# Rework of the feature-interaction pipeline: aligned pair transposes with in-place and swapped copies, four transpose banks, whole chunks split by parity between two copy engines, and transposes issued ahead across blocks

A Trainium2 kernel in raw Bass, reviewed for correctness before it was run.

## The reference

~~~python
import numpy as np
import jax
import jax.numpy as jnp
def _softmax(x, axis=-1):
    return jax.nn.softmax(x, axis=axis)
def _gelu(x):
    return jax.nn.gelu(x, approximate=True)
def _silu(x):
    return jax.nn.silu(x)
def _sigmoid(x):
    return jax.nn.sigmoid(x)
def _layernorm(x, axis=-1, eps=1e-05):
    m = jnp.mean(x, axis=axis, keepdims=True)
    v = jnp.var(x, axis=axis, keepdims=True)
    return (x - m) / jnp.sqrt(v + eps)
def _scatter_add(tgt, idx, src, axis=0):
    return tgt.at[idx].add(src)
def _segment_sum(src, seg, n):
    return jax.ops.segment_sum(src, seg, n)
kernel_name = 'mk_rec_standalone_d1_rec_r8_f1486a'
def setup_inputs(seed: int=0):
    np.random.seed(seed)
    _w = jnp.asarray
    def _rec_inputs():
        import jax
        import jax.numpy as jnp
        _rk = jax.random.key(seed)
        r_feature = -0.0002422 + 0.999987 * jax.random.normal(jax.random.fold_in(_rk, 1), (2048, 200, 64), jnp.float32)
        return r_feature
    r_feature = _rec_inputs()
    def _L0_rec_setup():
        import jax, jax.numpy as jnp
        import numpy as np
        B, F, E = (256, 200, 64)
        key = jax.random.key(seed)
        k1, k2 = jax.random.split(key)
        feature = jax.random.normal(k1, (B, F, E), dtype=jnp.float32)
        weight = 0.01 * jax.random.normal(k2, (F, E, E), dtype=jnp.float32)
        return {'feature': feature, 'weight': weight}
    _L0_rec_all = _L0_rec_setup()
    _L0_rec_in = {k: v for k, v in _L0_rec_all.items() if k in ('weight',)}
    del _L0_rec_all
    return {'r_feature': r_feature, 'L0_rec_weight': _L0_rec_in['weight']}
def reference(r_feature, L0_rec_weight):
    import jax
    import jax.numpy as jnp
    def _L0_rec_ref(feature, weight):
        import jax, jax.numpy as jnp
        import numpy as np
        B, F, E = (256, 200, 64)
        bilinear = jnp.einsum('bie,ied->bid', feature, weight)
        out = jnp.einsum('bid,bjd->bij', bilinear, feature)
        return out
    y = _L0_rec_ref(r_feature, L0_rec_weight)
    return y
_drawn_inputs = setup_inputs
def setup_inputs(seed=0):
    import zlib
    import numpy as np
    out = dict(_drawn_inputs(seed))
    spreads = {}
    factors = {}
    for name, (base, spread) in spreads.items():
        noise = np.random.default_rng([zlib.crc32(name.encode()), seed]).standard_normal(out[name].shape)
        drawn = base * np.exp(spread * noise) if base else spread * noise
        out[name] = jnp.asarray(drawn.astype(out[name].dtype))
    for name, factor in factors.items():
        out[name] = (out[name] * factor).astype(out[name].dtype)
    return out
~~~

## The kernel before

This version passed the check below.

~~~python
from contextlib import ExitStack
import concourse.bass as bass
from concourse import mybir
from concourse.alu_op_type import AluOpType as ALU
F32 = mybir.dt.float32
def feature_interaction(nc, feature, weight, out):
    B, F, E = feature.shape
    NB = 128
    BLOCKS = B // NB
    FH = F // 2
    BANK = 512
    WB = BANK // NB
    CF = 2 * WB
    CHUNKS = F // CF
    COPIES = CHUNKS + 1
    XSLOTS = 3
    PB = 2
    PAIRS = NB // PB
    SETS = 4
    BL_SET = 2
    OSLOTS = 5
    FA = FH // 16 * 16
    WPARTS = 4
    WF = FH // WPARTS
    assert 2 * E == 128 and F % CF == 0 and B % NB == 0 and FH % WPARTS == 0
    assert PB * F <= BANK and PAIRS % SETS == 0 and CHUNKS % 2 == 1
    feature_v = feature.rearrange("b f e -> b (f e)")
    weight_v = weight.rearrange("(m h) e d -> h e m d", h=2)
    out_v = out.rearrange("b (m h) j -> m b (h j)", h=2)
    ctx = ExitStack()
    with ctx:
        def sbuf(name, shape):
            return ctx.enter_context(nc.sbuf_tensor(name, shape, F32))
        def sem(name):
            return ctx.enter_context(nc.semaphore(name))
        w = sbuf("w", [128, FH, 128])
        ident = sbuf("ident", [128, 128])
        x = sbuf("x", [128, 1 + XSLOTS * CF, E])
        ft = sbuf("ft", [128, NB, F + 1])
        bl = sbuf("bl", [128, NB, FH])
        staging = sbuf("staging", [FH, OSLOTS, PB, 2, F])
        ps = [ctx.enter_context(nc.psum_tensor(f"ps{q}", [128, 2, BANK], F32)) for q in range(SETS)]
        w_zeroed = sem("w_zeroed")
        w_loaded = [sem(f"w_loaded{i}") for i in range(WPARTS)]
        x_loaded = [sem(f"x_loaded{i}") for i in range(XSLOTS)]
        x_zeroed = sem("x_zeroed")
        ident_zero = sem("ident_zero")
        ident_ready = sem("ident_ready")
        transposed = sem("transposed")
        ft_low = sem("ft_low")
        ft_high = sem("ft_high")
        bilinear_done = sem("bilinear_done")
        bl_stored = sem("bl_stored")
        scores_done = sem("scores_done")
        staged_even = sem("staged_even")
        staged_odd = sem("staged_odd")
        out_written = [sem(f"out_written{i}") for i in range(OSLOTS)]
        block = ctx.enter_context(nc.Block())
        def uses(total, slots, slot):
            return (total - slot + slots - 1) // slots
        def blocks(engine, body):
            body(0)
            with engine.Fori(1, BLOCKS) as n:
                body(n)
        def wait_count(engine, semaphore, count):
            if not (isinstance(count, int) and count == 0):
                engine.wait_ge(semaphore, count)
        @block.sync
        def _(sp):
            def load_x(n, k):
                slot = k % XSLOTS
                if k >= XSLOTS:
                    sp.wait_ge(transposed, n * COPIES + k - XSLOTS + 2)
                elif not isinstance(n, int):
                    sp.wait_ge(transposed, n * COPIES)
                before = 1 if slot == 0 and k > 0 else 0
                place = 1 + CF * slot
                sp.dma_start(x[:, place - before:place + CF, :],
                             feature_v[bass.ds(n * NB, NB), E * (CF * k - before):E * CF * (k + 1)]
                             ).then_inc(x_loaded[slot], 16)
            def store(n, s):
                sp.wait_ge(staged_odd if s % 2 else staged_even, n * (PAIRS // 2) + s // 2 + 1)
                for a, b in ((0, FA), (FA, FH)):
                    sp.dma_start(out_v[a:b, bass.ds(n * NB + PB * s, PB), :], staging[a:b, s % OSLOTS]
                                 ).then_inc(out_written[s % OSLOTS], 16)
            def body(n, last=False):
                for k in range(XSLOTS, CHUNKS):
                    load_x(n, k)
                if not last:
                    for k in range(XSLOTS):
                        load_x(n + 1, k)
                for s in range(PAIRS):
                    store(n, s)
            for k in range(XSLOTS):
                load_x(0, k)
            for part in range(WPARTS):
                for h in range(2):
                    sp.dma_start(w[64 * h:64 * h + 64, WF * part:WF * (part + 1), 64 * h:64 * h + 64],
                                 weight_v[h, :, WF * part:WF * (part + 1), :]
                                 ).then_inc(w_loaded[part], 16)
            with sp.Fori(0, BLOCKS - 1) as n:
                body(n)
            body(BLOCKS - 1, last=True)
            for slot in range(OSLOTS):
                sp.wait_ge(out_written[slot], 32 * BLOCKS * uses(PAIRS, OSLOTS, slot))
        @block.gpsimd
        def _(pool):
            nc.gpsimd.memset(ident[:], 0.0).then_inc(ident_zero, 1)
            pool.wait_ge(ident_zero, 1)
            nc.gpsimd.affine_select(out=ident[:], in_=ident[:], compare_op=ALU.not_equal, fill=1.0,
                                    base=0, pattern=[[-1, 128]], channel_multiplier=1
                                    ).then_inc(ident_ready, 1)
            pool.wait_ge(ident_ready, 1)
            for part in range(WPARTS):
                for h in range(2):
                    if part + h:
                        pool.wait_ge(w_zeroed, 2 * part + h)
                    nc.gpsimd.memset(w[64 * h:64 * h + 64, WF * part:WF * (part + 1),
                                       64 * (1 - h):64 * (1 - h) + 64], 0.0).then_inc(w_zeroed, 1)
        @block.tensor
        def _(pe):
            def transposes(n, k):
                if k < CHUNKS:
                    pe.wait_ge(x_loaded[k % XSLOTS],
                               16 * (n * uses(CHUNKS, XSLOTS, k % XSLOTS) + k // XSLOTS + 1))
                if k >= 2:
                    pe.wait_ge(ft_low, n * COPIES + k - 1)
                    pe.wait_ge(ft_high, n * CHUNKS + k - 1)
                else:
                    wait_count(pe, staged_odd if k else staged_even, n * (PAIRS // 2))
                for c in range(CF if k < CHUNKS else 1):
                    place = CF * (k % XSLOTS) + c
                    if k == CHUNKS:
                        place = CF * ((k - 1) % XSLOTS + 1)
                    last = nc.tensor.transpose(ps[k % 2][:, c // WB, NB * (c % WB):NB * (c % WB + 1)],
                                               x[:, place:place + 2, :], ident[:])
                last.then_inc(transposed, 1)
            def bilinear(n, k):
                pe.wait_ge(ft_low, n * COPIES + k + 1)
                pe.wait_ge(ft_high, n * CHUNKS + k + 1)
                if k >= 2:
                    pe.wait_ge(bl_stored, n * CHUNKS + k - 1)
                elif k == 0:
                    wait_count(pe, staged_odd if BL_SET % 2 else staged_even, n * (PAIRS // 2))
                for c in range(WB):
                    m = WB * k + c
                    if isinstance(n, int) and n == 0 and m % WF == 0:
                        pe.wait_ge(w_loaded[m // WF], 32)
                        pe.wait_ge(w_zeroed, 2 * (m // WF + 1))
                    last = nc.tensor.matmul(ps[BL_SET][:, k % 2, NB * c:NB * (c + 1)], w[:, m, :],
                                            ft[:, :, 2 * m + 1], start=True, stop=True)
                last.then_inc(bilinear_done, 1)
            def scores(n, s):
                if s == 0:
                    pe.wait_ge(ft_low, (n + 1) * COPIES)
                    pe.wait_ge(bl_stored, (n + 1) * CHUNKS)
                if s >= SETS:
                    pe.wait_ge(staged_odd if s % 2 else staged_even,
                               n * (PAIRS // 2) + (s - SETS) // 2 + 1)
                elif s == SETS - 1:
                    wait_count(pe, staged_odd if s % 2 else staged_even, n * (PAIRS // 2))
                for b in range(PB):
                    for h in range(2):
                        last = nc.tensor.matmul(ps[s % SETS][0:FH, h, F * b:F * (b + 1)],
                                                bl[64 * h:64 * h + 64, PB * s + b, :],
                                                ft[64 * h:64 * h + 64, PB * s + b, 1 - h:1 - h + F],
                                                start=True, stop=True)
                last.then_inc(scores_done, 1)
            def body(n):
                transposes(n, 0)
                for k in range(CHUNKS):
                    transposes(n, k + 1)
                    bilinear(n, k)
                for s in range(PAIRS):
                    scores(n, s)
            pe.wait_ge(ident_ready, 1)
            pe.wait_ge(x_zeroed, 1)
            blocks(pe, body)
        def copy_to_ft(engine, copy, stored, n, k, bank):
            engine.wait_ge(transposed, n * COPIES + k + 1)
            windows = WB if k < CHUNKS else 1
            at = CF * k + WB * bank
            copy(ft[:, :, at:at + windows],
                 ps[k % 2][:, bank, 0:NB * windows].rearrange("p (c b) -> p b c", b=NB)
                 ).then_inc(stored, 1)
        def stage_pair(engine, copy, staged, n, s):
            slot = s % OSLOTS
            engine.wait_ge(scores_done, n * PAIRS + s + 1)
            wait_count(engine, out_written[slot], 32 * (n * uses(PAIRS, OSLOTS, slot) + s // OSLOTS))
            copy(staging[:, slot, :, :, :].rearrange("p b h j -> p h b j"),
                 ps[s % SETS][0:FH, :, 0:PB * F].rearrange("p h (b j) -> p h b j", j=F)
                 ).then_inc(staged, 1)
        @block.vector
        def _(dve):
            def body(n):
                for k in range(COPIES):
                    copy_to_ft(dve, nc.vector.tensor_copy, ft_low, n, k, 0)
                for s in range(0, PAIRS, 2):
                    stage_pair(dve, nc.vector.tensor_copy, staged_even, n, s)
            nc.vector.memset(x[:, 0, :], 0.0).then_inc(x_zeroed, 1)
            blocks(dve, body)
        @block.scalar
        def _(act):
            def copy_to_bl(n, k):
                act.wait_ge(bilinear_done, n * CHUNKS + k + 1)
                nc.scalar.copy(bl[:, :, WB * k:WB * (k + 1)],
                               ps[BL_SET][:, k % 2, :].rearrange("p (c b) -> p b c", b=NB)
                               ).then_inc(bl_stored, 1)
            def body(n):
                copy_to_ft(act, nc.scalar.copy, ft_high, n, 0, 1)
                for k in range(1, CHUNKS):
                    copy_to_ft(act, nc.scalar.copy, ft_high, n, k, 1)
                    copy_to_bl(n, k - 1)
                copy_to_bl(n, CHUNKS - 1)
                for s in range(1, PAIRS, 2):
                    stage_pair(act, nc.scalar.copy, staged_odd, n, s)
            blocks(act, body)
def kernel(r_feature, L0_rec_weight):
    import numpy as np
    import concourse.bacc as bacc
    from concourse.bass_utils import run_bass_kernel_spmd
    nc = bacc.Bacc("TRN2", target_bir_lowering=False, num_devices=1, dynamic_dma_scratch_size=512)
    feature = np.ascontiguousarray(r_feature)
    weight = np.ascontiguousarray(L0_rec_weight)
    B, F, _ = feature.shape
    feature_dram = nc.dram_tensor("feature_dram", feature.shape, F32, kind="ExternalInput").ap()
    weight_dram = nc.dram_tensor("weight_dram", weight.shape, F32, kind="ExternalInput").ap()
    out_dram = nc.dram_tensor("out_dram", (B, F, F), F32, kind="ExternalOutput").ap()
    feature_interaction(nc, feature_dram, weight_dram, out_dram)
    done = run_bass_kernel_spmd(nc, [{"feature_dram": feature, "weight_dram": weight}], core_ids=[0])
    return done.results[0]["out_dram"]
~~~

## The change

The kernel now transposes each feature pair once instead of transposing every overlapping window. It builds the second parity of `ft` with two partition-swapping copies out of the same PSUM bank. Vector takes the even chunks and pairs and Scalar the odd ones, each with its own semaphores. Transposes run two chunks ahead, and the next block's first two are issued around the current block's scores. The weight load is cut into ten parts interleaved with the first block's feature loads.

~~~diff
--- before.py
+++ after.py
@@ -11,20 +11,19 @@
     BANK = 512
     WB = BANK // NB
     CF = 2 * WB
     CHUNKS = F // CF
-    COPIES = CHUNKS + 1
-    XSLOTS = 3
+    AHEAD = 2
+    XSLOTS = 4
     PB = 2
     PAIRS = NB // PB
-    SETS = 4
-    BL_SET = 2
-    OSLOTS = 5
+    SETS = 3
+    OSLOTS = 4
     FA = FH // 16 * 16
-    WPARTS = 4
+    WPARTS = 10
     WF = FH // WPARTS
     assert 2 * E == 128 and F % CF == 0 and B % NB == 0 and FH % WPARTS == 0
-    assert PB * F <= BANK and PAIRS % SETS == 0 and CHUNKS % 2 == 1
+    assert PB * F <= BANK and PAIRS % OSLOTS == 0 and PAIRS % SETS == 1 and CHUNKS % 4 == 1
     feature_v = feature.rearrange("b f e -> b (f e)")
     weight_v = weight.rearrange("(m h) e d -> h e m d", h=2)
     out_v = out.rearrange("b (m h) j -> m b (h j)", h=2)
     ctx = ExitStack()
@@ -34,76 +33,87 @@
         def sem(name):
             return ctx.enter_context(nc.semaphore(name))
         w = sbuf("w", [128, FH, 128])
         ident = sbuf("ident", [128, 128])
-        x = sbuf("x", [128, 1 + XSLOTS * CF, E])
+        x = sbuf("x", [128, XSLOTS, CF * E])
         ft = sbuf("ft", [128, NB, F + 1])
         bl = sbuf("bl", [128, NB, FH])
         staging = sbuf("staging", [FH, OSLOTS, PB, 2, F])
-        ps = [ctx.enter_context(nc.psum_tensor(f"ps{q}", [128, 2, BANK], F32)) for q in range(SETS)]
+        ps = [ctx.enter_context(nc.psum_tensor(f"ps{q}", [128, 2, BANK], F32)) for q in range(4)]
+        transpose_bank = [ps[3][:, 0, :], ps[3][:, 1, :], ps[2][:, 0, :], ps[2][:, 1, :]]
+        bilinear_bank = [ps[1][:, 0, :], ps[1][:, 1, :]]
         w_zeroed = sem("w_zeroed")
         w_loaded = [sem(f"w_loaded{i}") for i in range(WPARTS)]
         x_loaded = [sem(f"x_loaded{i}") for i in range(XSLOTS)]
-        x_zeroed = sem("x_zeroed")
         ident_zero = sem("ident_zero")
         ident_ready = sem("ident_ready")
         transposed = sem("transposed")
-        ft_low = sem("ft_low")
-        ft_high = sem("ft_high")
+        in_place = [sem("in_place_even"), sem("in_place_odd")]
+        swapped = [sem("swapped_even"), sem("swapped_odd")]
         bilinear_done = sem("bilinear_done")
-        bl_stored = sem("bl_stored")
+        bl_stored = [sem("bl_stored_even"), sem("bl_stored_odd")]
         scores_done = sem("scores_done")
-        staged_even = sem("staged_even")
-        staged_odd = sem("staged_odd")
+        staged = [sem("staged_even"), sem("staged_odd")]
         out_written = [sem(f"out_written{i}") for i in range(OSLOTS)]
         block = ctx.enter_context(nc.Block())
-        def uses(total, slots, slot):
-            return (total - slot + slots - 1) // slots
+        def of_parity(total, q):
+            return (total + 1 - q) // 2
+        def chunks_done(n, k):
+            return n * of_parity(CHUNKS, k % 2) + k // 2 + 1
+        def pairs_done(n, s):
+            return n * (PAIRS // 2) + s // 2 + 1
+        chunk_slot = [k % XSLOTS for k in range(CHUNKS - 1)] + [1]
         def blocks(engine, body):
             body(0)
-            with engine.Fori(1, BLOCKS) as n:
+            with engine.Fori(1, BLOCKS - 1) as n:
                 body(n)
-        def wait_count(engine, semaphore, count):
-            if not (isinstance(count, int) and count == 0):
-                engine.wait_ge(semaphore, count)
+            body(BLOCKS - 1)
+        def has_next(n):
+            return not (isinstance(n, int) and n == BLOCKS - 1)
+        def starts(n):
+            return isinstance(n, int) and n == 0
         @block.sync
         def _(sp):
             def load_x(n, k):
-                slot = k % XSLOTS
-                if k >= XSLOTS:
-                    sp.wait_ge(transposed, n * COPIES + k - XSLOTS + 2)
-                elif not isinstance(n, int):
-                    sp.wait_ge(transposed, n * COPIES)
-                before = 1 if slot == 0 and k > 0 else 0
-                place = 1 + CF * slot
-                sp.dma_start(x[:, place - before:place + CF, :],
-                             feature_v[bass.ds(n * NB, NB), E * (CF * k - before):E * CF * (k + 1)]
+                slot = chunk_slot[k]
+                before = [c for c in range(CHUNKS) if chunk_slot[c] == slot and c < k]
+                if before:
+                    sp.wait_ge(transposed, n * CHUNKS + before[-1] + 1)
+                elif not starts(n):
+                    last = max(c for c in range(CHUNKS) if chunk_slot[c] == slot)
+                    sp.wait_ge(transposed, (n - 1) * CHUNKS + last + 1)
+                sp.dma_start(x[:, slot, :],
+                             feature_v[bass.ds(n * NB, NB), E * CF * k:E * CF * (k + 1)]
                              ).then_inc(x_loaded[slot], 16)
+            def load_w(part):
+                for h in range(2):
+                    sp.dma_start(w[64 * h:64 * h + 64, WF * part:WF * (part + 1), 64 * h:64 * h + 64],
+                                 weight_v[h, :, WF * part:WF * (part + 1), :]
+                                 ).then_inc(w_loaded[part], 16)
             def store(n, s):
-                sp.wait_ge(staged_odd if s % 2 else staged_even, n * (PAIRS // 2) + s // 2 + 1)
+                sp.wait_ge(staged[s % 2], pairs_done(n, s))
                 for a, b in ((0, FA), (FA, FH)):
                     sp.dma_start(out_v[a:b, bass.ds(n * NB + PB * s, PB), :], staging[a:b, s % OSLOTS]
                                  ).then_inc(out_written[s % OSLOTS], 16)
-            def body(n, last=False):
+            def body(n):
                 for k in range(XSLOTS, CHUNKS):
+                    if starts(n) and k % 2 == 0 and k // 2 < WPARTS:
+                        load_w(k // 2)
                     load_x(n, k)
-                if not last:
+                if has_next(n):
                     for k in range(XSLOTS):
                         load_x(n + 1, k)
                 for s in range(PAIRS):
                     store(n, s)
-            for k in range(XSLOTS):
-                load_x(0, k)
-            for part in range(WPARTS):
-                for h in range(2):
-                    sp.dma_start(w[64 * h:64 * h + 64, WF * part:WF * (part + 1), 64 * h:64 * h + 64],
-                                 weight_v[h, :, WF * part:WF * (part + 1), :]
-                                 ).then_inc(w_loaded[part], 16)
-            with sp.Fori(0, BLOCKS - 1) as n:
-                body(n)
-            body(BLOCKS - 1, last=True)
+            load_x(0, 0)
+            load_x(0, 1)
+            load_w(0)
+            load_x(0, 2)
+            load_x(0, 3)
+            load_w(1)
+            blocks(sp, body)
             for slot in range(OSLOTS):
-                sp.wait_ge(out_written[slot], 32 * BLOCKS * uses(PAIRS, OSLOTS, slot))
+                sp.wait_ge(out_written[slot], 32 * BLOCKS * PAIRS // OSLOTS)
         @block.gpsimd
         def _(pool):
             nc.gpsimd.memset(ident[:], 0.0).then_inc(ident_zero, 1)
             pool.wait_ge(ident_zero, 1)
@@ -119,103 +129,104 @@
                                        64 * (1 - h):64 * (1 - h) + 64], 0.0).then_inc(w_zeroed, 1)
         @block.tensor
         def _(pe):
             def transposes(n, k):
-                if k < CHUNKS:
-                    pe.wait_ge(x_loaded[k % XSLOTS],
-                               16 * (n * uses(CHUNKS, XSLOTS, k % XSLOTS) + k // XSLOTS + 1))
-                if k >= 2:
-                    pe.wait_ge(ft_low, n * COPIES + k - 1)
-                    pe.wait_ge(ft_high, n * CHUNKS + k - 1)
-                else:
-                    wait_count(pe, staged_odd if k else staged_even, n * (PAIRS // 2))
-                for c in range(CF if k < CHUNKS else 1):
-                    place = CF * (k % XSLOTS) + c
-                    if k == CHUNKS:
-                        place = CF * ((k - 1) % XSLOTS + 1)
-                    last = nc.tensor.transpose(ps[k % 2][:, c // WB, NB * (c % WB):NB * (c % WB + 1)],
-                                               x[:, place:place + 2, :], ident[:])
+                slot = chunk_slot[k]
+                pe.wait_ge(x_loaded[slot],
+                           16 * (n * chunk_slot.count(slot) + chunk_slot[0:k].count(slot) + 1))
+                if k >= 4:
+                    pe.wait_ge(swapped[k % 2], chunks_done(n, k - 4))
+                elif k < AHEAD:
+                    if not starts(n):
+                        pe.wait_ge(swapped[k % 2], chunks_done(n - 1, CHUNKS - 1 - 3 * k))
+                elif not starts(n):
+                    pe.wait_ge(staged[(PAIRS - 2) % 2], pairs_done(n - 1, PAIRS - 2))
+                for c in range(WB):
+                    last = nc.tensor.transpose(transpose_bank[k % 4][:, NB * c:NB * (c + 1)],
+                                               x[:, slot, 2 * E * c:2 * E * (c + 1)], ident[:])
                 last.then_inc(transposed, 1)
             def bilinear(n, k):
-                pe.wait_ge(ft_low, n * COPIES + k + 1)
-                pe.wait_ge(ft_high, n * CHUNKS + k + 1)
+                pe.wait_ge(in_place[k % 2], chunks_done(n, k))
                 if k >= 2:
-                    pe.wait_ge(bl_stored, n * CHUNKS + k - 1)
-                elif k == 0:
-                    wait_count(pe, staged_odd if BL_SET % 2 else staged_even, n * (PAIRS // 2))
+                    pe.wait_ge(bl_stored[k % 2], chunks_done(n, k - 2))
+                elif not starts(n):
+                    pe.wait_ge(staged[(PAIRS - 3) % 2], pairs_done(n - 1, PAIRS - 3))
                 for c in range(WB):
                     m = WB * k + c
-                    if isinstance(n, int) and n == 0 and m % WF == 0:
+                    if starts(n) and m % WF == 0:
                         pe.wait_ge(w_loaded[m // WF], 32)
                         pe.wait_ge(w_zeroed, 2 * (m // WF + 1))
-                    last = nc.tensor.matmul(ps[BL_SET][:, k % 2, NB * c:NB * (c + 1)], w[:, m, :],
+                    last = nc.tensor.matmul(bilinear_bank[k % 2][:, NB * c:NB * (c + 1)], w[:, m, :],
                                             ft[:, :, 2 * m + 1], start=True, stop=True)
                 last.then_inc(bilinear_done, 1)
             def scores(n, s):
                 if s == 0:
-                    pe.wait_ge(ft_low, (n + 1) * COPIES)
-                    pe.wait_ge(bl_stored, (n + 1) * CHUNKS)
+                    for k in (CHUNKS - 2, CHUNKS - 1):
+                        pe.wait_ge(swapped[k % 2], chunks_done(n, k))
+                        pe.wait_ge(bl_stored[k % 2], chunks_done(n, k))
+                    if not starts(n):
+                        pe.wait_ge(staged[(PAIRS - 1) % 2], pairs_done(n - 1, PAIRS - 1))
                 if s >= SETS:
-                    pe.wait_ge(staged_odd if s % 2 else staged_even,
-                               n * (PAIRS // 2) + (s - SETS) // 2 + 1)
-                elif s == SETS - 1:
-                    wait_count(pe, staged_odd if s % 2 else staged_even, n * (PAIRS // 2))
+                    pe.wait_ge(staged[(s - SETS) % 2], pairs_done(n, s - SETS))
                 for b in range(PB):
                     for h in range(2):
                         last = nc.tensor.matmul(ps[s % SETS][0:FH, h, F * b:F * (b + 1)],
                                                 bl[64 * h:64 * h + 64, PB * s + b, :],
                                                 ft[64 * h:64 * h + 64, PB * s + b, 1 - h:1 - h + F],
                                                 start=True, stop=True)
                 last.then_inc(scores_done, 1)
             def body(n):
-                transposes(n, 0)
                 for k in range(CHUNKS):
-                    transposes(n, k + 1)
+                    if k + AHEAD < CHUNKS:
+                        transposes(n, k + AHEAD)
                     bilinear(n, k)
+                if has_next(n):
+                    transposes(n + 1, 0)
                 for s in range(PAIRS):
                     scores(n, s)
+                    if s == SETS and has_next(n):
+                        transposes(n + 1, 1)
             pe.wait_ge(ident_ready, 1)
-            pe.wait_ge(x_zeroed, 1)
+            for k in range(AHEAD):
+                transposes(0, k)
             blocks(pe, body)
-        def copy_to_ft(engine, copy, stored, n, k, bank):
-            engine.wait_ge(transposed, n * COPIES + k + 1)
-            windows = WB if k < CHUNKS else 1
-            at = CF * k + WB * bank
-            copy(ft[:, :, at:at + windows],
-                 ps[k % 2][:, bank, 0:NB * windows].rearrange("p (c b) -> p b c", b=NB)
-                 ).then_inc(stored, 1)
-        def stage_pair(engine, copy, staged, n, s):
+        def copy_in_place(engine, copy, n, k):
+            engine.wait_ge(transposed, n * CHUNKS + k + 1)
+            if k < AHEAD and not starts(n):
+                engine.wait_ge(scores_done, n * PAIRS)
+            pairs = transpose_bank[k % 4].rearrange("p (c b) -> p b c", b=NB)
+            copy(ft[:, :, CF * k + 1:CF * (k + 1):2], pairs).then_inc(in_place[k % 2], 1)
+        def copy_swapped(copy, k):
+            pairs = transpose_bank[k % 4].rearrange("p (c b) -> p b c", b=NB)
+            copy(ft[64:128, :, CF * k:CF * (k + 1):2], pairs[0:64])
+            copy(ft[0:64, :, CF * k + 2:CF * (k + 1) + 1:2], pairs[64:128]).then_inc(swapped[k % 2], 1)
+        def copy_to_bl(engine, copy, n, k):
+            engine.wait_ge(bilinear_done, n * CHUNKS + k + 1)
+            copy(bl[:, :, WB * k:WB * (k + 1)],
+                 bilinear_bank[k % 2].rearrange("p (c b) -> p b c", b=NB)).then_inc(bl_stored[k % 2], 1)
+        def stage_pair(engine, copy, n, s):
             slot = s % OSLOTS
             engine.wait_ge(scores_done, n * PAIRS + s + 1)
-            wait_count(engine, out_written[slot], 32 * (n * uses(PAIRS, OSLOTS, slot) + s // OSLOTS))
+            if s >= OSLOTS or not starts(n):
+                engine.wait_ge(out_written[slot], 32 * (n * (PAIRS // OSLOTS) + s // OSLOTS))
             copy(staging[:, slot, :, :, :].rearrange("p b h j -> p h b j"),
                  ps[s % SETS][0:FH, :, 0:PB * F].rearrange("p h (b j) -> p h b j", j=F)
-                 ).then_inc(staged, 1)
+                 ).then_inc(staged[s % 2], 1)
+        def copies(engine, copy, n, q):
+            for k in range(q, CHUNKS, 2):
+                copy_in_place(engine, copy, n, k)
+                if k >= 2:
+                    copy_to_bl(engine, copy, n, k - 2)
+                copy_swapped(copy, k)
+            copy_to_bl(engine, copy, n, k)
+            for s in range(q, PAIRS, 2):
+                stage_pair(engine, copy, n, s)
         @block.vector
         def _(dve):
-            def body(n):
-                for k in range(COPIES):
-                    copy_to_ft(dve, nc.vector.tensor_copy, ft_low, n, k, 0)
-                for s in range(0, PAIRS, 2):
-                    stage_pair(dve, nc.vector.tensor_copy, staged_even, n, s)
-            nc.vector.memset(x[:, 0, :], 0.0).then_inc(x_zeroed, 1)
-            blocks(dve, body)
+            blocks(dve, lambda n: copies(dve, nc.vector.tensor_copy, n, 0))
         @block.scalar
         def _(act):
-            def copy_to_bl(n, k):
-                act.wait_ge(bilinear_done, n * CHUNKS + k + 1)
-                nc.scalar.copy(bl[:, :, WB * k:WB * (k + 1)],
-                               ps[BL_SET][:, k % 2, :].rearrange("p (c b) -> p b c", b=NB)
-                               ).then_inc(bl_stored, 1)
-            def body(n):
-                copy_to_ft(act, nc.scalar.copy, ft_high, n, 0, 1)
-                for k in range(1, CHUNKS):
-                    copy_to_ft(act, nc.scalar.copy, ft_high, n, k, 1)
-                    copy_to_bl(n, k - 1)
-                copy_to_bl(n, CHUNKS - 1)
-                for s in range(1, PAIRS, 2):
-                    stage_pair(act, nc.scalar.copy, staged_odd, n, s)
-            blocks(act, body)
+            blocks(act, lambda n: copies(act, nc.scalar.copy, n, 1))
 def kernel(r_feature, L0_rec_weight):
     import numpy as np
     import concourse.bacc as bacc
     from concourse.bass_utils import run_bass_kernel_spmd
~~~

## The check

The check is the build for the chip, then a run in the instruction-level simulator with its race detector on. The run must end, and the outputs must be finite and agree with the reference within bounds. The ways it can end:

A. it passes
B. a data race: two accesses to the same memory (SBUF, PSUM or DRAM) that nothing orders, a PSUM bank conflict among them
C. a semaphore race: a wait that different increments can meet, or an increment or clear that is not ordered with a wait and can change what the wait sees
D. deadlock or hang: instructions wait on each other for ever, whether the build finds the cycle, the simulator stops, or the run times out
E. NaN or inf turns up in an output or on the way
F. wrong values: finite, but they differ from the reference by more than the check allows
G. a read of memory that was never written or still holds another tile's data, or an access out of bounds
H. the build refuses the kernel: no space, an operand or instruction that the hardware rules do not allow, or a check of the builder such as low-precision accumulation
I. the chip stops the program with an error

## The review, before the run

Constants: BLOCKS=16, CHUNKS=25, PAIRS=64, SETS=3, OSLOTS=4, XSLOTS=4, WPARTS=10, WF=10. Every assertion holds (64%3=1, 25%4=1).

**Layout of `ft`.** The scheme needs position t to hold feature t-1 in the lower half and feature t in the upper half.
- `copy_in_place` writes 8k+1, +3, +5, +7 on both halves, which is correct for pairs (8k+2c, 8k+2c+1).
- `copy_swapped` puts `pairs[0:64]` at upper 8k+2c and `pairs[64:128]` at lower 8k+2+2c. The last index is 200 of 201.
- Lower column 0 and upper column 200 are never written. Scores read lower 1..200 and upper 0..199, so neither is read. Dropping `x_zeroed` is safe.

**PSUM banks.**
- Transposes with k>=4 wait for `swapped` of k-4, which used the same bank and parity.
- Across blocks, `CHUNKS - 1 - 3 * k` gives chunk 24 (bank 0) for k=0 and chunk 21 (bank 1) for k=1. Both banks lie in `ps[3]`, which scores never use.
- k=2 and k=3 use `ps[2]`, whose last score pair is 62 (62%3=2), and they wait for it.
- Bilinear k=0 and k=1 use `ps[1]`, last used by pair 61, and wait for it.
- `scores(n, 0)` uses `ps[0]` and waits for pair 63 of the previous block. It also waits for `swapped` and `bl_stored` of chunks 23 and 24, which frees `ps[1]` and `ps[2]`.
- Later pairs wait for s-3.
- Vector and Scalar never read one bank together: chunk banks split by parity, and neighbouring pairs use different `ps` tensors.

**Reuse of `ft` and `bl`.** Each copy engine waits `scores_done, n * PAIRS` before its first chunk of a new block, so no write overtakes the old scores. Bilinear waits for `in_place` of its own chunk. Chunk k always belongs to the same engine, and swapped writes touch only even columns while bilinear reads odd ones.

**Feature slots.** `chunk_slot` uses slots 0..3 for 6, 7, 6 and 6 chunks. Chunk 24 takes slot 1 after chunk 21. The waits in `load_x` name 21 for that, and 20, 24, 22, 23 as last users across blocks. The transpose wait for chunk 24 is 16*(7n+7), which matches. Each slot has one load in flight.

**Counts.** `transposed` rises in order (n,0), (n,1), ..., because the prologue, the `k + AHEAD` calls and the two calls around scores keep sequence. `of_parity` gives 13 and 12. `out_written` gains 32 per use, 16 uses per block, and ends at 8192, which is the final wait. Vector owns staging slots 0 and 2, Scalar 1 and 3. Each weight part waits for both loads (32) and for 2(p+1) zero fills; Pool makes 20.

**Deadlock.**
- Tensor issues T(k+2), then B(k). The copy engine does in-place(k), bl(k-2), swapped(k). T(k+2) needs swapped(k-2), which needs B(k-4).
- Sync loads the next block's four chunks before the stores. These need at most T(n,24), which precedes the scores. T(n+1,1), inside the scores, therefore has its data.
- `load_w(p)` for p>=2 is issued once T(0,2p-5) is done, and Tensor first needs that part at chunk floor(2.5p). No cycle.

**Space and hardware rules.** SBUF use is 226,816 bytes per partition, less than the 228,224 before. Eight PSUM banks are used. Swapped copies start at partitions 0 and 64 with 64 rows and have one PSUM input each; the Trainium skill's page "VectorE: DVE Perf Modes" concerns two SBUF inputs, which do not occur here.

**Numerics.** Everything stays fp32 with the same matmuls, each `start=True, stop=True`.

**Least trusted place.** The first copy in `copy_swapped` carries no increment. Its completion is covered by the increment on the second copy of the same engine. Both engines run strictly in order, and Tensor's "last" pattern relied on the same property before. The stepped slices and the `n - 1` loop expressions are new to this kernel but ordinary.

Chances: A 86, B 5, C 1, D 2, E 0.5, F 1.5, G 1, H 2.5, I 0.5.
Forecast: A

## The result

The version passed the check.

## Why

No run with a part left out is shown. The pass covers the whole version, and the reasons below come from reading the code. Each broken variant named here was not run.

**Layout of `ft`.** Scores need feature t-1 in the lower half of column t and feature t in the upper half.
- `ft[:, :, CF * k + 1:CF * (k + 1):2]` puts pair (2p, 2p+1) at column 2p+1, which satisfies both halves.
- The swapped copies put feature 2p at upper column 2p and feature 2p+1 at lower column 2p+2. Moving the lower copy's slice two columns down, to start at `CF * k`, would put the odd features of the lower half two columns off and leave lower column 200, which the scores read, unwritten.
- Lower column 0 and upper column 200 stay unwritten. The slice `1 - h:1 - h + F` reads lower 1..200 and upper 0..199, so neither is read.

**Transpose banks across blocks.** Tensor issues `transposes(n + 1, 0)` before the scores of block n. Its bank, `ps[3][:, 0, :]`, was last used by chunk 24, because `CHUNKS % 4 == 1`. The wait `chunks_done(n - 1, CHUNKS - 1 - 3 * k)` names chunk 24 for k=0 and chunk 21 for k=1. A wait for chunk 20 at k=0 would let the transpose overwrite the bank while Vector still copies chunk 24.

**Banks shared with scores.** With SETS=3, the last users of `ps[0]`, `ps[1]` and `ps[2]` are pairs 63, 61 and 62.
- Bilinear waits for `PAIRS - 3`, transposes 2 and 3 wait for `PAIRS - 2`, and `scores(n, 0)` waits for `PAIRS - 1`.
- Naming pair 62 for bilinear would test Vector's semaphore. That says nothing of Scalar's read of pair 61, so the bank would be open to a race.
- In the other direction, the waits of `scores(n, 0)` on `swapped` and `bl_stored` of chunks 23 and 24 free `ps[2]` and `ps[1]`. Each copy engine runs in order, so those counts also cover all earlier chunks.

**Reuse of `ft` and `bl`.** `engine.wait_ge(scores_done, n * PAIRS)` precedes the first `ft` write of each block after the first on each copy engine, and the first `bl` write comes later in the same stream. Scalar has already waited for pair 63 in order to stage it. Vector's last staged pair is 62, so without this line Vector could overwrite `ft` while the scores of pair 63 read it.

**Feature slots.** Chunk 24 takes slot 1, so the slots hold 6, 7, 6 and 6 chunks per block. `load_x` and `transposes` both derive their counts from `chunk_slot`. A fixed `CHUNKS // XSLOTS` (6) loads per block would be wrong for slot 1 from block 1 on.

**Progress.** Transpose k+2 waits for `swapped` of chunk k-2. That copy follows `copy_to_bl` of chunk k-4, whose matmul Tensor issued earlier. Sync issues the next block's four loads before the stores, but they need at most transpose 24 of the current block, which Tensor issues before any score.

**Output counts.** Each staging slot gains 32 per use over 16 uses per block, and the final wait is 8192.

**Not settled.** The first copy of `copy_swapped` has no increment and is covered only by later increments on the same engine, the nearest being the second copy's. The pass shows that the check accepts this. The evidence does not say which rule of the detector accepts it, how wide the numerical margin was, or whether the change is faster.

## On a chip

The completion of the first swapped copy, inferred from a later copy on the same engine, remains open on silicon: the Trainium skill's page "VectorE: DVE Perf Modes" reports that an op's last columns can be seen stale by the next Vector op when no semaphore stands between them, and it does not measure this pattern. The copies between partition halves 0 and 64 on Vector and Scalar rest on the code and this simulator pass alone; no chip run is shown.

## The review in hindsight

The forecast was right. The step that decided it was naming the last user of every PSUM bank with real numbers ("chunk 24 (bank 0) for k=0 and chunk 21 (bank 1) for k=1", then pairs 61, 62 and 63) and matching each to the wait in the code. The column count that found "Lower column 0 and upper column 200 are never written" also closed the question raised by the removal of `x_zeroed`.

The review chose the unincremented first copy of `copy_swapped` as the place of least trust. That was a fair choice, since it is the one copy on the copy engines that carries no increment of its own.

One small slip did no harm: the statement that `load_w(p)` for p>=2 follows transpose 2p-5 gives -1 for p=2. That load follows no transpose at all, because `load_x(0, 3)` carries no wait in block 0.

The review says rightly that each copy engine waits for `scores_done`. It does not add that only Vector depends on that line, since Scalar has already waited for pair 63.

## What to carry to other kernels

When work is issued ahead across a block boundary, write down the last user of each bank and slot from the code's own mapping (here 25 % 4 and 64 % 3 for the banks, `chunk_slot` for the feature slots), and check that the wait names that user on the semaphore of the engine that reads it. When a semaphore is split by parity, a count on one half does not by itself show the other engine's progress. When a zero fill is removed, list the columns that are never written and compare them with every read slice.
